# A change to a kernel

A Trainium2 kernel in Tile for eight cores. Each change is traced through the code before it is run; then its result is given, and at the end why.

## The inputs

From the reference program:

~~~python
kernel_name = 'mk_audio_tower_d1_tok_audfeat2048_r4_898000'
~~~

The reference program's inputs, by name, type and shape, before any split over the cores:

~~~text
x: bfloat16 [64, 750, 1]
L0_tok_W: bfloat16 [512, 128]
L0_tok_b: bfloat16 [512]
L0_attn_Wq: bfloat16 [512, 2048]
L0_attn_bq: bfloat16 [2048]
L0_attn_Wk: bfloat16 [512, 2048]
L0_attn_bk: bfloat16 [2048]
L0_attn_Wv: bfloat16 [512, 2048]
L0_attn_bv: bfloat16 [2048]
L0_attn_Wo: bfloat16 [2048, 512]
L0_attn_bo: bfloat16 [512]
L0_ffn_gate_w: bfloat16 [2816, 512]
L0_ffn_down_w: bfloat16 [512, 1408]
L0_ffn_gate_norm_w: bfloat16 [512]
L0_ffn_down_norm_w: bfloat16 [1408]
~~~

## The kernel

This version passes the check below.

~~~python
import concourse.bass as bass
from concourse import mybir
from concourse.libnrt import CoreAddress
from concourse.replica_groups import get_dma_mask_from_physical, logical_to_physical_core_id
BF = mybir.dt.bfloat16
F16 = mybir.dt.float16
F32 = mybir.dt.float32
ALU = mybir.AluOpType
ACT = mybir.ActivationFunctionType
AX = mybir.AxisListType
AXES = ("core_a", "core_b", "hbm")
NB = 8
T = 10
D = 512
H = 16
INTER = 1408
GC = 352
DC = 64
NEG = -1.0e30
SCALE = 1.0 / (128.0 ** 0.5)
M16 = 1536.0
M32 = 12582912.0
EPS = 1e-5
def input_shard_spec():
    return {
        "x": (AXES, None, None),
        "L0_attn_Wq": (None, AXES),
        "L0_attn_Wk": (None, AXES),
        "L0_attn_Wv": (None, AXES),
        "L0_attn_bv": (AXES,),
        "L0_attn_Wo": (AXES, None),
        "L0_ffn_gate_w": (AXES, None),
        "L0_ffn_down_w": (AXES, None),
    }
def kernel(tc, ins, outs):
    nc = tc.nc
    ET = mybir.EngineType
    with (
        tc.sbuf_pool(name="sb", bufs=1) as sb,
        tc.psum_pool(name="pf", bufs=1) as pf,
        tc.psum_pool(name="ps", bufs=4) as ps,
        tc.manual_schedule(engines={ET.PE, ET.Activation, ET.DVE, ET.Pool, ET.SP}),
    ):
        body(tc, nc, ins, outs, sb, pf, ps)
def body(tc, nc, ins, outs, sb, pf, ps):
    vec, act, pe, pool = nc.vector, nc.scalar, nc.tensor, nc.gpsimd
    out = outs[0].rearrange("b t d -> (b t) d")
    def bank(shape, dt=F32):
        return ps.tile(shape, dt, name="bank", tag="bank")
    def tile(shape, dt, name):
        return sb.tile(shape, dt, name=name)
    def row(name):
        return ins[name].rearrange("(o n) -> o n", o=1)
    def mm(o, lhsT, rhs, start, stop=True):
        pe.matmul(o, lhsT, rhs, start=start, stop=stop, skip_group_check=True)
    x8 = tile([NB, 750], BF, "x8")
    W = tile([128, 4, 128], BF, "W")
    bcol = tile([128, 4], BF, "bcol")
    bb = tile([2, 512], BF, "bb")
    wq = tile([128, 4, 256], BF, "wq")
    wk = tile([128, 4, 256], BF, "wk")
    gw = tile([128, 3, 512], BF, "gw")
    dwa = tile([64, 4, 256], BF, "dwa")
    dwb = tile([64, 4, 96], BF, "dwb")
    wv = tile([128, 4, 256], BF, "wv")
    wo = tile([128, 2, 512], BF, "wo")
    cbq = tile([128, 8, 256], BF, "cbq")
    cbk = tile([128, 8, 256], BF, "cbk")
    cv4 = tile([128, 2, 4], BF, "cv4")
    nc.vector.memset(cv4[:], 0.0)
    g1 = tile([96, 512], BF, "g1")
    g2a = tile([4, 256], BF, "g2a")
    g2m = tile([1, 4, 96], BF, "g2m")
    ld = nc.sync.dma_start
    act.dma_start(out=wq[:], in_=ins["L0_attn_Wq"].rearrange("(c d) n -> d c n", d=128))
    ld(out=W[:], in_=ins["L0_tok_W"].rearrange("(c d) p -> d c p", d=128))
    act.dma_start(out=bb[0:1, :], in_=row("L0_tok_b"))
    ld(out=x8[:], in_=ins["x"].rearrange("b s o -> b (s o)"))
    ld(out=bcol[:], in_=ins["L0_tok_b"].rearrange("(c d) -> d c", d=128))
    ld(out=gw[:, 0:2, :], in_=ins["L0_ffn_gate_w"][0:256, :].rearrange("(c d) n -> d c n", c=2))
    ld(out=gw[0:96, 2, :], in_=ins["L0_ffn_gate_w"][256:352, :])
    for t, n in ((wk, "L0_attn_Wk"), (wv, "L0_attn_Wv")):
        for c in range(2):
            sel = slice(2 * c, 2 * c + 2)
            ld(out=t[:, sel, :], in_=ins[n].rearrange("(c d) n -> d c n", c=4)[:, sel, :])
    ld(out=cv4[:].rearrange("p h j -> p (h j)")[:, 1:8:6], in_=ins["L0_attn_bv"].rearrange("(h d) -> d h", d=128))
    ld(out=bb[1:2, :], in_=row("L0_attn_bo"))
    act.preload_act_table(ACT.Exp)
    fillsrc = tile([128, 512], BF, "fillsrc")
    vec.memset(fillsrc[:], 0.0)
    mean_w = tile([128, 128], BF, "mean_w")
    vec.memset(mean_w[:], 1.0 / 512.0)
    ones = tile([2, 128], BF, "ones")
    vec.memset(ones[:], 1.0)
    ones32 = tile([128, 128], F32, "ones32")
    vec.memset(ones32[:], 1.0)
    wsum = tile([128, 4], F32, "wsum")
    vec.memset(wsum[:], 0.0)
    PT96 = tile([128, 3, 32], BF, "PT96")
    vec.memset(PT96[:], 0.0)
    PT80 = tile([128, 96], BF, "PT80")
    vec.memset(PT80[:], 0.0)
    st2 = tile([96, 2], F32, "st2")
    vec.memset(st2[:], 1.0)
    m16 = tile([128, 1], F32, "m16")
    vec.memset(m16[:], M16)
    nm16 = tile([128, 1], F32, "nm16")
    vec.memset(nm16[:], -M16)
    UT = [tile([128, 4, 96], BF, "UT%d" % i) for i in range(4)]
    for u in UT:
        vec.memset(u[:, :, 90:96], 0.0)
    wT = tile([32, 96], BF, "wT")
    vec.memset(wT[:, 90:96], 0.0)
    R2 = tile([128, 90], BF, "R2")
    st2b = tile([96, 4, 32], BF, "st2b")
    vec.memset(st2b[:], 0.0)
    irep = tile([96, 32], F32, "irep")
    Pblk = tile([96, 3, 128], BF, "Pblk")
    vec.memset(Pblk[:], 0.0)
    onesb = tile([128, 1], BF, "onesb")
    vec.memset(onesb[:], 1.0)
    ident = tile([128, 128], BF, "ident")
    pool.memset(ident[:], 1.0)
    pool.affine_select(out=ident[:], in_=ident[:], pattern=[[-1, 128]], compare_op=ALU.is_equal,
                       fill=0.0, base=0, channel_multiplier=1)
    dTp = pf.tile([128, 11, DC], BF, name="dTp")
    LB = [pf.tile([128, 512], F32, name="LB%d" % i) for i in range(2)]
    L = [b[0:96, 0:256].rearrange("p (h t) -> p h t", h=8) for b in LB]
    h2f = pf.tile([128, 512], F32, name="h2")
    h2 = h2f[0:96, :]
    H = [h2f[0:96, 0:256], LB[0][0:96, 256:512]]
    def warm(b, n):
        for _ in range(n):
            mm(b[0:96, 0:256], mean_w[:, 0:96], fillsrc[:, 0:256], True)
    Mq = tile([128, 256], BF, "Mq")
    Mk = tile([128, 256], BF, "Mk")
    cqrow = tile([128, 256], BF, "cqrow")
    ckrow = tile([128, 256], BF, "ckrow")
    Mqall = tile([128, 8, 256], BF, "Mqall")
    Mkall = tile([128, 8, 256], BF, "Mkall")
    wsgall = tile([128, 8, 3], F32, "wsgall")
    wsdall = tile([128, 8, 1], F32, "wsdall")
    Mvo = [tile([128, 512], BF, "Mvo%d" % i) for i in range(2)]
    Mvoall = [tile([128, 8, n], BF, "Mvoall%d" % i) for i, n in enumerate((512, 256, 256))]
    E4 = tile([4, 512], BF, "E4")
    Eall = tile([32, 512], BF, "Eall")
    gT = [tile([128, 4, n], BF, "gT%d" % i) for i, n in enumerate((256, 96))]
    gall = [tile([128, 8, 4, 256], BF, "gall0"), tile([128, 4, 8, 96], BF, "gall1")]
    dT = tile([128, 11, DC], BF, "dT")
    dall = tile([128, 8, 11, DC], BF, "dall")
    finall = [tile([80, 8, n], BF, "finall%d" % i) for i, n in enumerate((256, 256))]
    shared = [Mqall[:], Mkall[:], cbq[0:97:32], cbk[0:97:32], wsgall[:], wsdall[:], Mvoall[0][:], Mvoall[1][:], Mvoall[2][:], Eall[:],
              gall[0][:], gall[1][:], dall[:], finall[0][:], finall[1][:]]
    with tc.collective(replica_groups=[list(range(8))], shared_outs=shared, sems=len(shared)) as cc:
        used = []
        def gather(dst, src, pat="R p f -> S p R f"):
            i = len(used)
            used.append(i)
            inc = cc.remote_dma_broadcast_einops(dst, src, remote_sem=cc.sems[i], repeat=pat)
            return lambda: cc.wait_inc(cc.sems[i], inc, acquire=[dst])
        ld(out=cbq[1:98:32], in_=ins["L0_attn_bq"].rearrange("(o r n) -> o r n", o=1, r=8).to_broadcast([4, 8, 256]))
        ld(out=cbk[1:98:32], in_=ins["L0_attn_bk"].rearrange("(o r n) -> o r n", o=1, r=8).to_broadcast([4, 8, 256]))
        phalf = tile([128, 1], F32, "phalf")
        pool.memset(phalf[:], 0.5)
        mhalf = tile([128, 1], F32, "mhalf")
        pool.memset(mhalf[:], -0.5)
        mone = tile([128, 1], F32, "mone")
        pool.memset(mone[:], -1.0)
        w32 = tile([96, 8, 2, 2], BF, "w32")
        pool.memset(w32[:], 1.0)
        ident16 = tile([128, 128], F16, "ident16")
        pool.tensor_copy(ident16[:], ident[:])
        identf = tile([96, 96], F32, "identf")
        pool.tensor_copy(identf[:], ident[0:96, 0:96])
        repl = tile([32, 3, 32], BF, "repl")
        pool.tensor_copy(repl[:], ident[0:32, 0:32].unsqueeze(1).to_broadcast([32, 3, 32]))
        mask0 = tile([32, 32], BF, "mask0")
        pool.memset(mask0[:], NEG)
        for k in range(T):
            pool.affine_select(out=mask0[:], in_=mask0[:], pattern=[[-1, 32]], compare_op=ALU.not_equal,
                               fill=0.0, base=-3 * k, channel_multiplier=1)
        maskh = tile([32, 8, 32], BF, "maskh")
        pool.tensor_copy(maskh[:], mask0[:].unsqueeze(1).to_broadcast([32, 8, 32]))
        warm(h2, 8)
        mps = bank([128, 128])
        for c in range(4):
            mm(mps[:], mean_w[:], W[:, c, :], c == 0, c == 3)
        Wc = tile([128, 4, 129], BF, "Wc")
        for c in range(2):
            sel = slice(2 * c, 2 * c + 2)
            vec.tensor_tensor(out=Wc[:, sel, 0:128], in0=W[:, sel, :], in1=mps[:].unsqueeze(1).to_broadcast([128, 2, 128]),
                              op=ALU.subtract)
        wtp = bank([128, 4, 128], BF)
        for c in range(4):
            pe.transpose(wtp[:, c, :], W[:, c, :], ident[:])
        WT = tile([128, 512], BF, "WT")
        act.copy(WT[:], wtp[:].rearrange("p c d -> p (c d)"))
        xt = bank([128, T, NB], BF)
        for n in range(T):
            pe.transpose(xt[:, n, :], x8[:, 64 * n:64 * n + 128], ident[0:NB, 0:NB])
        vec.tensor_copy(PT96[:, 0:2, 0:30].rearrange("p g (n b) -> p g n b", b=3),
                        xt[:, :, 0:6].rearrange("p n (g b) -> p g n b", g=2))
        vec.tensor_copy(PT96[:, 2, 0:30].rearrange("p (n b) -> p n b", b=3)[:, :, 0:2], xt[:, :, 6:8])
        act.copy(PT80[:, 0:80].rearrange("p (b n) -> p n b", b=NB), xt[:])
        mq = bank([128, 256])
        for c in range(4):
            mm(mq[:], Wc[:, c, 0:128], wq[:, c, :], c == 0, c == 3)
        mpb = LB[1][:, 0:1]
        for c in range(4):
            mm(mpb, mean_w[:], bcol[:, c:c + 1], c == 0, c == 3)
        act.copy(Mq[:], mq[:])
        wait_Mq = gather(Mqall[:], Mq[:])
        mm(h2, PT96[:].rearrange("p g t -> p (g t)"), WT[:], True, False)
        mm(h2, ones[0:1, 0:96], bb[0:1, :], False)
        def w_abs(r):
            vec.tensor_reduce(out=wsum[:, r:r + 1], in_=gw[:, r, :], axis=AX.X, op=ALU.add, apply_absolute_value=True)
        w_abs(0)
        vec.tensor_tensor(out=Wc[:, :, 128], in0=bcol[:], in1=mpb.to_broadcast([128, 4]), op=ALU.subtract)
        st = tile([96, 6], F32, "st")
        vec.bn_stats(out=st[:], in_=h2)
        mv1 = tile([96, 2], F32, "mv1")
        vec.bn_aggr(out=mv1[:], in_=st[:])
        vec.tensor_scalar(out=mv1[:, 1:2], in0=mv1[:, 1:2], scalar1=EPS, scalar2=None, op0=ALU.add)
        rstd = st2[:, 0:1]
        mk = bank([128, 256])
        for c in range(4):
            mm(mk[:], Wc[:, c, 0:128], wk[:, c, :], c == 0, c == 3)
        act.copy(Mk[:], mk[:])
        wait_Mk = gather(Mkall[:], Mk[:])
        pool.tensor_tensor(out=st2[:, 0:1], in0=mv1[:, 1:2], in1=mhalf[0:96, :], op=ALU.pow)
        w_abs(1)
        cqp = bank([128, 256])
        for c in range(4):
            mm(cqp[:], Wc[:, c, 128:129].to_broadcast([128, 128]), wq[:, c, :], c == 0)
        act.copy(cqrow[:], cqp[:])
        wait_cq = gather(cbq[0:97:32], cqrow[0:97:32])
        mvT = tile([128, 2, 128], BF, "mvT")
        def mv_mm(h):
            mv = bank([128, 129])
            for c in range(4):
                mm(mv[:], wv[:, c, 128 * h:128 * h + 128], Wc[:, c, :], c == 0, c == 3)
            act.copy(mvT[:, h, :], mv[:, 0:128])
            act.copy(cv4[:, h, 2 * h:2 * h + 1], mv[:, 128:129])
        mv_mm(0)
        mv_mm(1)
        ptok = bank([96, 128], BF)
        pe.transpose(ptok[:], PT96[:].rearrange("p g t -> p (g t)"), ident[:])
        ckp = bank([128, 256])
        for c in range(4):
            mm(ckp[:], Wc[:, c, 128:129].to_broadcast([128, 128]), wk[:, c, :], c == 0)
        act.copy(ckrow[:], ckp[:])
        Pn = tile([96, 128], BF, "Pn")
        vec.tensor_scalar(out=Pn[:], in0=ptok[:], scalar1=rstd, scalar2=None, op0=ALU.mult)
        pool.tensor_copy(wo[0:96, 0, 0:1], Pn[:, 0:1])
        for h in range(2):
            ld(out=wo[:, h, :], in_=ins["L0_attn_Wo"][128 * h:128 * h + 128, :])
        wait_ck = gather(cbk[0:97:32], ckrow[0:97:32])
        gabs = tile([96, 512], BF, "gabs")
        act.activation(out=gabs[:], in_=gw[0:96, 2, :], func=ACT.Abs, accum_out=wsum[0:96, 2:3])
        wait_wsg = gather(wsgall[:], wsum[:, 0:3])
        pool.memset(dwa[:, 0, 0:1], 0.0)
        pool.memset(dwb[:, 0, 0:1], 0.0)
        dwd = ins["L0_ffn_down_w"].rearrange("p (r n) -> p r n", r=4)
        ld(out=dwa[:], in_=dwd[:, :, 0:256])
        ld(out=dwb[:], in_=dwd[:, :, 256:352])
        ld(out=g1[:], in_=row("L0_ffn_gate_norm_w").to_broadcast([96, 512]))
        g2d = ins["L0_ffn_down_norm_w"].rearrange("(r n) -> r n", r=4)
        ld(out=g2a[:], in_=g2d[:, 0:256])
        ld(out=g2m[:], in_=g2d[:, 256:352].unsqueeze(0))
        bones = tile([96, 3, 32], BF, "bones")
        pool.memset(bones[:], 1.0)
        pool.affine_select(out=bones[:], in_=bones[:], pattern=[[-32, 3], [0, 32]], compare_op=ALU.is_ge,
                           fill=0.0, base=0, channel_multiplier=1)
        pool.affine_select(out=bones[:], in_=bones[:], pattern=[[32, 3], [0, 32]], compare_op=ALU.is_ge,
                           fill=0.0, base=31, channel_multiplier=-1)
        pool.memset(finall[0][:, 1:8, :], 0.0)
        vec.tensor_copy(st2b[:, :, 0:2], st2[:].unsqueeze(1).to_broadcast([96, 4, 2]))
        pnp = bank([128, 96], BF)
        pe.transpose(pnp[:], Pn[:], ident[0:96, 0:96])
        PnT = tile([128, 90], BF, "PnT")
        vec.tensor_copy(PnT[:].rearrange("p (g t) -> p g t", g=3), pnp[:].rearrange("p (g t) -> p g t", g=3)[:, :, 0:30])
        r2p = bank([128, 96], BF)
        pe.transpose(r2p[:], st2b[:].rearrange("p q j -> p (q j)"), ident[0:96, 0:96])
        vec.tensor_copy(R2[:].rearrange("p (g t) -> p g t", g=3), r2p[:].rearrange("p (g t) -> p g t", g=3)[:, :, 0:30])
        vec.tensor_reduce(out=irep[:], in_=ident[0:96, 0:96].rearrange("p (g j) -> p j g", g=3), axis=AX.X, op=ALU.add)
        dg = tile([96, 32], BF, "dg")
        vec.tensor_scalar(out=dg[:], in0=irep[:], scalar1=rstd, scalar2=None, op0=ALU.mult)
        for g in range(3):
            vec.tensor_copy(Pblk[32 * g:32 * g + 32, g, :], Pn[32 * g:32 * g + 32, :])
        def mean_abs(wait, allt, n, name, P, sp):
            wait()
            k = allt.shape[1] * allt.shape[2]
            sp = sp[:, 0:k]
            pe.matmul(sp, ones32[:, 0:P], allt[:].rearrange("p r j -> p (r j)"), start=True, stop=True, skip_group_check=True)
            junk = tile([P, k], F32, name + "j")
            m = tile([P, 1], F32, name + "m")
            act.activation(out=junk[:], in_=sp, func=ACT.Identity, scale=1.0 / n, accum_out=m[:])
            inv = tile([P, 1], F32, name + "i")
            pool.tensor_scalar(out=m[:], in0=m[:], scalar1=EPS, scalar2=None, op0=ALU.max)
            pool.tensor_tensor(out=inv[:], in0=m[:], in1=mone[0:P, :], op=ALU.pow)
            return m, inv
        warm(LB[0], 2)
        wait_Mq()
        Q = tile([128, 3, 160, 3], BF, "Q")
        K = tile([128, 2, 8, 90], BF, "K")
        Qv = Q[:].rearrange("p g (n k) b -> p k (g n) b", k=16)
        qb = [bank([128, 4, 90]) for _ in range(4)]
        for blk in range(16):
            mm(qb[blk // 4][:, blk % 4, :], Mqall[:, blk // 2, 128 * (blk % 2):128 * (blk % 2) + 128], PnT[:], blk % 4 == 0, False)
        wait_cq()
        for k in range(4):
            for b4 in range(4):
                r, o = 2 * b4 + k // 2, 128 * (k % 2)
                mm(qb[b4][:, k, :], cbq[32 * b4:32 * b4 + 2, r, o:o + 128], R2[32 * b4:32 * b4 + 2, :], False)
        for b4 in range(4):
            src = qb[b4][:].rearrange("p k (m b) -> p k m b", b=3)
            (vec.tensor_copy, act.copy)[b4 % 2](Qv[:, 4 * b4:4 * b4 + 4], src)
        wait_Mk()
        kb = [b[:, 0:360].rearrange("p (k n) -> p k n", k=4) for b in (LB[0], LB[1], h2f)] + [bank([128, 4, 90])]
        for b4 in range(4):
            for k in range(4):
                mm(kb[b4][:, k, :], Mkall[:, 4 * (b4 % 2) + k, 128 * (b4 // 2):128 * (b4 // 2) + 128], PnT[:], k == 0, False)
        wait_ck()
        for k in range(4):
            for b4 in range(4):
                mm(kb[b4][:, k, :], cbk[32 * b4:32 * b4 + 2, 4 * (b4 % 2) + k, 128 * (b4 // 2):128 * (b4 // 2) + 128],
                   R2[32 * b4:32 * b4 + 2, :], False)
        def k_ev(b4, e):
            e(K[:, b4 // 2, 4 * (b4 % 2):4 * (b4 % 2) + 4, :], kb[b4][:])
        k_ev(0, vec.tensor_copy)
        k_ev(1, act.copy)
        wait_Mvo, mvb = [], []
        def mvo(h):
            b = bank([128, 512])
            mm(b[:], mvT[:, h, :], wo[:, h, :], True)
            mvb.append(b)
        def mvo_ev(h):
            act.copy(Mvo[h][:], mvb[h][:])
        def mvo_ag(k):
            src = Mvo[0][:] if k == 0 else Mvo[1][:, 256 * (k - 1):256 * k]
            wait_Mvo.append(gather(Mvoall[k][:], src))
        mvo(0)
        mvo_ev(0)
        mvo_ag(0)
        k_ev(2, vec.tensor_copy)
        k_ev(3, act.copy)
        wmg, wig = mean_abs(wait_wsg, wsgall, 2.0 * INTER * D, "g", 128, bank([128, 512]))
        gq = tile([128, 3, 512], F16, "gq")
        def blk(a, b, k):
            if k < 8:
                return a[:, k % 4, 128 * (k // 4):128 * (k // 4) + 128]
            return b.rearrange("p r n -> p (r n)")[:, 128 * (k - 8):128 * (k - 8) + 128]
        for i in range(2):
            if i:
                for kc in range(11):
                    pe.transpose(dTp[:, kc, :], blk(dwa[:], dwb[:], kc), ident[0:64, 0:64])
            mm(L[i], repl[:].rearrange("p g j -> p (g j)"), maskh[:], True, False)
            for r in range(8):
                h = 2 * r + i
                for g in range(3):
                    mm(L[i][32 * g:32 * g + 30, r, 0:30], Q[:, g, h * T:h * T + T, :].rearrange("p t b -> p (t b)"),
                       K[:, i, r, 30 * g:30 * g + 30], False)
        mx = tile([96, 2, 8], F32, "mx")
        Ds = [tile([96, 4, 32], F32, "Ds%d" % i) for i in range(4)]
        Ex = [tile([96, 4, 32], BF, "Ex%d" % i) for i in range(4)]
        sm = tile([96, 2, 8], F32, "sm")
        A = [tile([96, 4, 32], BF, "A%d" % i) for i in range(4)]
        AT = [tile([96, 4, 32], BF, "AT%d" % i) for i in range(4)]
        wtmp = tile([96, 2, 8, 32], F32, "wtmp")
        wred = tile([96, 2, 8], F32, "wred")
        rbc = tile([96, 32], BF, "rbc")
        ub = [None] * 4
        wait_g = [None, None]
        vt, ac = vec.tensor_copy, act.copy
        def sl(ch):
            return ch // 2, slice(4 * (ch % 2), 4 * (ch % 2) + 4)
        def s_exp(ch):
            i, s = sl(ch)
            vec.tensor_reduce(out=mx[:, i, s], in_=L[i][:, s, :], axis=AX.X, op=ALU.max)
            vec.tensor_tensor(out=Ds[ch][:], in0=L[i][:, s, :], in1=mx[:, i, s].unsqueeze(2).to_broadcast([96, 4, 32]), op=ALU.subtract)
            act.activation(out=Ex[ch][:], in_=Ds[ch][:], func=ACT.Exp, scale=SCALE)
        def s_norm(ch):
            i, s = sl(ch)
            vec.tensor_reduce(out=sm[:, i, s], in_=Ex[ch][:], axis=AX.X, op=ALU.add)
            vec.reciprocal(out=sm[:, i, s], in_=sm[:, i, s])
            (pool if ch < 3 else vec).tensor_tensor(out=A[ch][:], in0=Ex[ch][:], op=ALU.mult,
                                                    in1=sm[:, i, s].unsqueeze(2).to_broadcast([96, 4, 32]))
        def s_t(ch):
            vec.transpose(out=AT[ch][:].rearrange("p h t -> p (h t)"), in_=A[ch][:].rearrange("p h t -> p (h t)"))
        def s_w(ch):
            i, s = sl(ch)
            pool.tensor_tensor(out=wtmp[:, i, s], in0=A[ch][:], in1=rbc[:].unsqueeze(1).to_broadcast([96, 4, 32]), op=ALU.mult)
        def u_mm(ch):
            ub[ch] = bank([128, 3, 4, 30])
            for g in range(3):
                mm(ub[ch][:, g], Pblk[:, g, :], AT[ch][:, :, 0:30].rearrange("p h (n b) -> p h b n", b=3), g == 0)
        def u_ev(ch, parts):
            lo = 0
            for e, n in parts:
                e(UT[ch][:, lo:lo + n, 0:90].rearrange("p h (g j) -> p h g j", g=3),
                  ub[ch][:, :, lo:lo + n, :].rearrange("p g h j -> p h g j"))
                lo += n
        def o_mm(ch, ks=range(4), half=None):
            i, s = sl(ch)
            for k in ks:
                if half is None:
                    for j in range(2):
                        mm(H[j], UT[ch][:, k, :], Mvoall[0][:, s.start + k, 256 * j:256 * j + 256], False, False)
                else:
                    mm(H[half], UT[ch][:, k, :], Mvoall[1 + half][:, s.start + k, :], False, False)
        def w_red(i):
            vec.tensor_reduce(out=wred[:, i], in_=wtmp[:, i], axis=AX.X, op=ALU.add)
            vec.tensor_copy(w32[:, :, i, 0], wred[:, i, :])
        gtp = [None, None]
        def gate_t(j):
            gtp[j] = bank([128, 4, (256, 96)[j]], F16)
            for kc in range(4):
                for b in range(2):
                    if j == 0:
                        pe.transpose(gtp[0][:, kc, 128 * b:128 * b + 128], gq[:, b, kc * 128:kc * 128 + 128], ident16[:])
                    elif b == 0:
                        pe.transpose(gtp[1][:, kc, :], gq[0:96, 2, kc * 128:kc * 128 + 128], ident16[0:96, 0:96])
        def gate_ev(j):
            act.activation(out=gT[j][:], in_=gtp[j][:], func=ACT.Sign, bias=nm16[:])
        def gate_ag(j):
            wait_g[j] = gather(gall[j][:], gT[j][:], ("R p c f -> S p R c f", "R p c f -> S p c R f")[j])
        def gate_q(lo, n, P=128):
            pool.tensor_scalar(out=gq[0:P, lo:lo + n, :], in0=gw[0:P, lo:lo + n, :], scalar1=wig[0:P, :], scalar2=M16,
                               op0=ALU.mult, op1=ALU.add)
        gate_q(0, 1)
        s_exp(0)
        mvo(1)
        e4 = bank([4, 512])
        for h in range(2):
            mm(e4[:], cv4[:, h, :], wo[:, h, :], h == 0, h == 1)
        fb = bank([128, 512])
        rbp = fb[0:96, 0:32]
        mm(rbp, bones[:].rearrange("p g j -> p (g j)"), dg[:], True)
        s_exp(1)
        mvo_ev(1)
        for j in range(2):
            js = slice(256 * j, 256 * j + 256)
            mm(H[j], PT80[:], WT[:, js], True, False)
            mm(H[j], ones[:, 0:96], bb[:, js], False, False)
        s_norm(0)
        gate_q(1, 1)
        mvo_ag(1)
        mvo_ag(2)
        s_exp(2)
        act.copy(rbc[:], rbp)
        act.copy(E4[:], e4[:])
        s_t(0)
        s_norm(1)
        wait_E = gather(Eall[:], E4[:], "R p f -> S (R p) f")
        gate_q(2, 1, 96)
        u_mm(0)
        u_ev(0, [(ac, 4)])
        gate_t(0)
        s_exp(3)
        s_t(1)
        s_norm(2)
        s_w(0)
        u_mm(1)
        u_ev(1, [(ac, 4)])
        gate_ev(0)
        wait_Mvo[0]()
        o_mm(0)
        dabs = tile([128, 11, DC], BF, "dabs")
        act.activation(out=dabs[:], in_=dTp[:], func=ACT.Abs, accum_out=wsum[:, 3:4])
        s_norm(3)
        s_t(2)
        s_t(3)
        s_w(1)
        s_w(2)
        w_red(0)
        o_mm(1, range(2))
        u_mm(2)
        u_ev(2, [(vt, 4)])
        u_mm(3)
        u_ev(3, [(ac, 4)])
        o_mm(1, range(2, 4))
        s_w(3)
        wait_wsd = gather(wsdall[:], wsum[:, 3:4])
        gate_ag(0)
        w_red(1)
        wait_Mvo[1]()
        o_mm(2, half=0)
        wmd, wid = mean_abs(wait_wsd, wsdall, 1.0 * INTER * D, "d", 128, bank([128, 512]))
        o_mm(3, half=0)
        wtp2 = bank([32, 96], BF)
        pe.transpose(wtp2[:], w32[:].rearrange("p r i j -> p (r i j)"), ident[0:96, 0:96])
        vec.tensor_copy(wT[:, 0:90].rearrange("p (g b n) -> p g b n", g=3, b=3),
                        wtp2[:].rearrange("p (g t) -> p g t", g=3)[:, :, 0:30].rearrange("p g (n b) -> p g b n", b=3))
        wait_E()
        mm(H[0], wT[:], Eall[:, 0:256], False)
        st3 = tile([96, 2, 6], F32, "st3")
        vec.bn_stats(out=st3[:, 0], in_=H[0])
        wait_Mvo[2]()
        o_mm(2, half=1)
        mm(H[1], wT[:], Eall[:, 256:512], False)
        o_mm(3, half=1)
        vec.bn_stats(out=st3[:, 1], in_=H[1])
        dz = tile([128, 11, DC], F16, "dz")
        act.activation(out=dz[:], in_=dTp[:], func=ACT.Identity, scale=wid[:], bias=m16[:])
        gate_t(1)
        gate_ev(1)
        act.activation(out=dT[:], in_=dz[:], func=ACT.Sign, bias=nm16[:])
        act.preload_act_table(ACT.Silu)
        pool.memset(finall[1][:, 1:8, :], 0.0)
        wmgc = tile([96, 1], F32, "wmgc")
        pool.tensor_scalar(out=wmgc[:], in0=wmg[0:96, :], scalar1=EPS / 127.0, scalar2=None, op0=ALU.mult)
        m2 = tile([96, 2], F32, "m2")
        vec.bn_aggr(out=m2[:], in_=st3[:])
        y1 = tile([96, 512], F32, "y1")
        for j in range(2):
            js = slice(256 * j, 256 * j + 256)
            vec.scalar_tensor_tensor(out=y1[:, js], in0=H[j], scalar=m2[:, 0:1], in1=g1[:, js], op0=ALU.subtract, op1=ALU.mult)
        K1 = (EPS / 127.0) ** 2
        q1c = tile([96, 1], F32, "q1c")
        pool.tensor_scalar(out=q1c[:], in0=m2[:, 1:2], scalar1=(1.0 + EPS) * K1, scalar2=EPS * EPS * K1, op0=ALU.mult, op1=ALU.add)
        pool.tensor_tensor(out=q1c[:], in0=q1c[:], in1=mhalf[0:96, :], op=ALU.pow)
        wq1 = tile([96, 1], F32, "wq1")
        pool.tensor_scalar(out=wq1[:], in0=q1c[:], scalar1=wmgc[:], scalar2=1.0 / 127.0, op0=ALU.mult, op1=ALU.mult)
        gate_ag(1)
        wait_d = gather(dall[:], dT[:], "R p c f -> S p R c f")
        a1 = tile([96, 1], F32, "a1")
        vec.tensor_reduce(out=a1[:], in_=y1[:], axis=AX.X, op=ALU.max, apply_absolute_value=True)
        ag = tile([96, 1], F32, "ag")
        f1 = tile([96, 1], F32, "f1")
        ra1 = tile([96, 1], F32, "ra1")
        vec.reciprocal(out=ra1[:], in_=a1[:])
        vec.scalar_tensor_tensor(out=ag[:], in0=a1[:], scalar=wq1[:], in1=wmgc[:], op0=ALU.mult, op1=ALU.max)
        vec.scalar_tensor_tensor(out=f1[:], in0=ra1[:], scalar=127.0, in1=q1c[:], op0=ALU.mult, op1=ALU.min)
        xq = tile([96, 512], F16, "xq")
        xT = tile([128, 4, 96], BF, "xT")
        gcp = bank([128, 11])
        for b in range(2):
            mm(gcp[:, 4 * b:4 * b + 4], g2a[:, 128 * b:128 * b + 128], ident[0:4, 0:4], b == 0)
        for m in range(3):
            mm(gcp[:, 8 + m:9 + m], g2m[:].rearrange("o r q -> o (r q)")[:, 128 * m:128 * m + 128], ones[0:1, 0:1], False)
        warm(LB[1], 17)
        agp = bank([128, 96])
        pe.matmul(agp[:], ag[:].to_broadcast([96, 128]), identf[:], start=True, stop=True, skip_group_check=True)
        agb = tile([128, 96], F32, "agb")
        act.copy(agb[:], agp[:])
        g2c = tile([128, 11], F32, "g2c")
        act.copy(g2c[:], gcp[:])
        g2f = tile([128, 11, 80], BF, "g2f")
        act.copy(g2f[:], gcp[:].unsqueeze(2).to_broadcast([128, 11, 80]))
        warm(LB[1], 1)
        xp = []
        for j in range(2):
            js = slice(256 * j, 256 * j + 256)
            vec.tensor_scalar(out=xq[:, js], in0=y1[:, js], scalar1=f1[:], scalar2=M16, op0=ALU.mult, op1=ALU.add)
            xp.append(bank([128, 2, 96], F16))
            for c in range(2):
                pe.transpose(xp[j][:, c, :], xq[:, 256 * j + 128 * c:256 * j + 128 * c + 128], ident16[0:96, 0:96])
        for j in range(2):
            vec.scalar_tensor_tensor(out=xT[:, 2 * j:2 * j + 2, :], in0=xp[j][:], scalar=-M16,
                                     in1=agb[:].unsqueeze(1).to_broadcast([128, 2, 96]), op0=ALU.add, op1=ALU.mult)
        hh = tile([128, 11, 80], BF, "hh")
        y2 = tile([128, 11, 80], BF, "y2")
        sq = tile([128, 11, 80], BF, "sq")
        mxv = tile([128, 3, 80], BF, "mxv")
        h2s = tile([96, 512], F32, "h2s")
        for j in range(2):
            act.copy(h2s[:, 256 * j:256 * j + 256], H[j])
        stages = ((0, 2), (2, 3), (5, 3), (8, 2), (10, 1))
        sgs, yps = [None] * 5, [None] * 5
        ssq = h2f[0:80, 0:1]
        def g_mm(st_):
            k0, n = stages[st_]
            if k0 in (0, 8):
                wait_g[k0 // 8]()
            pp = []
            for u in range(2):
                p = bank([128, n, 80])
                for c in range(4):
                    for i in range(n):
                        k = k0 + i
                        mm(p[:, i, :], blk(gall[0][:, 4 * u:4 * u + 4, c, :], gall[1][:, c, 4 * u:4 * u + 4, :], k), xT[:, c, 0:80], c == 0 and i == 0, c == 3)
                if u == 0:
                    sgs[st_] = tile([128, n, 80], F32, "sg%d" % st_)
                    act.activation(out=sgs[st_][:], in_=p[:], func=ACT.Silu)
                yps[st_] = p
        def g_sel(st_):
            return slice(stages[st_][0], stages[st_][0] + stages[st_][1])
        def g_hh(st_):
            vec.tensor_tensor(out=hh[:, g_sel(st_), :], in0=sgs[st_][:], in1=yps[st_][:], op=ALU.mult)
        def g_sq(st_):
            act.activation(out=sq[:, g_sel(st_), :], in_=hh[:, g_sel(st_), :], func=ACT.Square)
        def g_y(st_, e=vec):
            sel = (slice(None), g_sel(st_), slice(None))
            e.tensor_tensor(out=y2[sel], in0=hh[sel], in1=g2f[sel], op=ALU.mult)
        def g_ss(st_):
            for i in range(stages[st_][1]):
                k = stages[st_][0] + i
                mm(ssq, sq[:, k, :], onesb[:], k == 0, k == 10)
        def g_mx(i, lo, hi):
            vec.tensor_reduce(out=mxv[:, i, :], in_=y2[:, lo:hi, :].rearrange("p k t -> p t k"), axis=AX.X, op=ALU.max,
                              apply_absolute_value=True)
        g_mm(0)
        g_mm(1)
        g_hh(0)
        g_sq(0)
        g_y(0)
        g_mx(0, 0, 2)
        g_mm(2)
        g_hh(1)
        g_sq(1)
        g_y(1, pool)
        g_ss(0)
        g_mm(3)
        g_hh(2)
        g_mx(1, 2, 5)
        g_ss(1)
        g_y(2, pool)
        g_mm(4)
        g_sq(2)
        g_hh(3)
        g_sq(3)
        vec.tensor_tensor(out=mxv[:, 0, :], in0=mxv[:, 0, :], in1=mxv[:, 1, :], op=ALU.max)
        g_hh(4)
        g_sq(4)
        g_ss(2)
        g_mx(2, 5, 8)
        vec.tensor_tensor(out=y2[:, 8:11, :], in0=hh[:, 8:11, :], in1=g2f[:, 8:11, :], op=ALU.mult)
        vec.tensor_tensor(out=mxv[:, 0, :], in0=mxv[:, 0, :], in1=mxv[:, 2, :], op=ALU.max)
        g_ss(3)
        g_ss(4)
        mt = bank([80, 4, 128], BF)
        for i, v in enumerate((y2[:, 8, :], y2[:, 9, :], y2[:, 10, :], mxv[:, 0, :])):
            pe.transpose(mt[:, i, :], v, ident[:])
        warm(LB[1], 8)
        vpre = tile([80, 1], F32, "vpre")
        K2 = (EPS / 127.0) ** 2
        vec.tensor_scalar(out=vpre[:], in0=ssq, scalar1=K2 / INTER, scalar2=EPS * K2, op0=ALU.mult, op1=ALU.add)
        pwi = tile([80, 1], F32, "pwi")
        pool.tensor_tensor(out=pwi[:], in0=vpre[:], in1=mhalf[0:80, :], op=ALU.pow)
        a2 = tile([80, 1], F32, "a2")
        vec.tensor_reduce(out=a2[:], in_=mt[:], axis=AX.XY, op=ALU.max, apply_absolute_value=True)
        f2 = tile([80, 1], F32, "f2")
        vec.reciprocal(out=a2[:], in_=a2[:])
        vec.scalar_tensor_tensor(out=f2[:], in0=a2[:], scalar=127.0, in1=pwi[:], op0=ALU.mult, op1=ALU.min)
        fbc = bank([128, 80])
        pe.matmul(fbc[:], f2[:].to_broadcast([80, 128]), identf[0:80, 0:80], start=True, stop=True, skip_group_check=True)
        warm(LB[1], 5)
        hT = tile([128, 11, 80], BF, "hT")
        hs = tile([128, 11, 80], F32, "hs")
        ops = [bank([80, 256]), bank([80, 256])]
        fbs = tile([128, 80], F32, "fbs")
        def q_s(lo, hi, e=vec, fb=fbc):
            e.tensor_tensor(out=hs[:, lo:hi, :], in0=y2[:, lo:hi, :], in1=fb[:].unsqueeze(1).to_broadcast([128, hi - lo, 80]),
                              op=ALU.mult)
        def q_r(lo, hi):
            vec.tensor_scalar(out=hT[:, lo:hi, :], in0=hs[:, lo:hi, :], scalar1=M32, scalar2=-M32, op0=ALU.add, op1=ALU.add)
        def d_mm(j, lo, hi):
            for c in range(lo, hi):
                mm(ops[j][:], hT[:, c, :], dall[:, 4 * j:4 * j + 4, c, :], c == 0, c == 10)
        q_s(0, 1)
        q_s(1, 3)
        q_r(0, 1)
        q_r(1, 3)
        q_s(3, 5)
        q_s(5, 7)
        act.copy(fbs[:], fbc[:])
        q_s(9, 11, pool, fbs)
        q_r(3, 5)
        q_r(5, 7)
        q_s(7, 9)
        q_r(7, 9)
        q_r(9, 11)
        wait_d()
        ad = tile([80, 1], F32, "ad")
        rf2 = tile([80, 1], F32, "rf2")
        wmdc = tile([80, 1], F32, "wmdc")
        vec.tensor_scalar(out=wmdc[:], in0=wmd[0:80, :], scalar1=EPS / 127.0, scalar2=None, op0=ALU.mult)
        vec.reciprocal(out=rf2[:], in_=f2[:])
        vec.tensor_scalar(out=ad[:], in0=rf2[:], scalar1=pwi[:], scalar2=wmdc[:], op0=ALU.mult, op1=ALU.mult)
        d_mm(0, 0, 3)
        d_mm(1, 0, 3)
        d_mm(0, 3, 11)
        ov = out.rearrange("(r i) d -> i r d", r=8)
        for j in range(2):
            if j:
                d_mm(1, 3, 11)
            vec.scalar_tensor_tensor(out=finall[j][:, 0, :], in0=ops[j][:], scalar=ad[:],
                                     in1=h2s[0:80, 256 * j:256 * j + 256], op0=ALU.mult, op1=ALU.add)
        base = len(used)
        for arm in tc.SwitchCoreId([mybir.EngineType.Pool]):
            rank = arm.logical % 8
            def phys(r):
                return logical_to_physical_core_id(arm.logical - rank + r, arm.node_id_4)
            if rank == 0:
                inc = sum(get_dma_mask_from_physical(phys(r), phys(0)).bit_count() for r in range(1, 8))
                for j in range(2):
                    cc.wait_inc(cc.sems[base + j], inc, acquire=[finall[j][:, 1:8, :]])
            else:
                to = CoreAddress.from_physical(phys(0))
                mask = get_dma_mask_from_physical(phys(rank), phys(0))
                for j in range(2):
                    cc.remote_dma(finall[j][:, rank, :], finall[j][:, 0, :], remote_sem=cc.sems[base + j],
                                  pid=to.pnc, routing_id=to.rid, dma_engine_mask=mask)
        for j in range(2):
            (nc.sync, nc.scalar)[j].dma_start(out=ov[:, :, 256 * j:256 * j + 256], in_=finall[j][:])
~~~

## The check

Each version is built for the chip and then run in the instruction-level simulator with its race detector on. The run must end, and the outputs must be finite and agree with the reference within bounds. A version can fail by a data race, a semaphore race, a deadlock, NaN or inf, wrong values, a read of memory that it has not written, or a refusal by the build. The simulator fills memory that was never written with NaN and refuses most reads of bytes that still belong to an earlier tile. Tile gives a tile its slot at its first write; tiles of one tag take their slots in the order in which the code first writes them, while other ready work may be reordered; a deadlock over slots is found when the kernel is built.

## Change 1, to the kernel above

~~~diff
--- before.py
+++ after.py
@@ -56,7 +56,9 @@
     x8 = tile([NB, 750], BF, "x8")
     W = tile([128, 4, 128], BF, "W")
     bcol = tile([128, 4], BF, "bcol")
-    bb = tile([2, 512], BF, "bb")
+    bb = tile([1, 512], BF, "bb")
+    Eb = tile([34, 512], BF, "Eb")
+    Eall = Eb[0:32, :]
     wq = tile([128, 4, 256], BF, "wq")
     wk = tile([128, 4, 256], BF, "wk")
     gw = tile([128, 3, 512], BF, "gw")
@@ -84,7 +86,7 @@
             sel = slice(2 * c, 2 * c + 2)
             ld(out=t[:, sel, :], in_=ins[n].rearrange("(c d) n -> d c n", c=4)[:, sel, :])
     ld(out=cv4[:].rearrange("p h j -> p (h j)")[:, 1:8:6], in_=ins["L0_attn_bv"].rearrange("(h d) -> d h", d=128))
-    ld(out=bb[1:2, :], in_=row("L0_attn_bo"))
+    ld(out=Eb[33:34, :], in_=row("L0_attn_bo"))
     act.preload_act_table(ACT.Exp)
     fillsrc = tile([128, 512], BF, "fillsrc")
     vec.memset(fillsrc[:], 0.0)
@@ -109,8 +111,8 @@
     UT = [tile([128, 4, 96], BF, "UT%d" % i) for i in range(4)]
     for u in UT:
         vec.memset(u[:, :, 90:96], 0.0)
-    wT = tile([32, 96], BF, "wT")
-    vec.memset(wT[:, 90:96], 0.0)
+    wT = tile([34, 96], BF, "wT")
+    vec.memset(wT[:], 1.0)
     R2 = tile([128, 90], BF, "R2")
     st2b = tile([96, 4, 32], BF, "st2b")
     vec.memset(st2b[:], 0.0)
@@ -143,7 +145,6 @@
     Mvo = [tile([128, 512], BF, "Mvo%d" % i) for i in range(2)]
     Mvoall = [tile([128, 8, n], BF, "Mvoall%d" % i) for i, n in enumerate((512, 256, 256))]
     E4 = tile([4, 512], BF, "E4")
-    Eall = tile([32, 512], BF, "Eall")
     gT = [tile([128, 4, n], BF, "gT%d" % i) for i, n in enumerate((256, 96))]
     gall = [tile([128, 8, 4, 256], BF, "gall0"), tile([128, 4, 8, 96], BF, "gall1")]
     dT = tile([128, 11, DC], BF, "dT")
@@ -267,6 +268,7 @@
         g2d = ins["L0_ffn_down_norm_w"].rearrange("(r n) -> r n", r=4)
         ld(out=g2a[:], in_=g2d[:, 0:256])
         ld(out=g2m[:], in_=g2d[:, 256:352].unsqueeze(0))
+        pool.tensor_copy(Eb[32:33, :], bb[0:1, :])
         bones = tile([96, 3, 32], BF, "bones")
         pool.memset(bones[:], 1.0)
         pool.affine_select(out=bones[:], in_=bones[:], pattern=[[-32, 3], [0, 32]], compare_op=ALU.is_ge,
@@ -434,6 +436,7 @@
         for h in range(2):
             mm(e4[:], cv4[:, h, :], wo[:, h, :], h == 0, h == 1)
         fb = bank([128, 512])
+        warm(fb, 2)
         rbp = fb[0:96, 0:32]
         mm(rbp, bones[:].rearrange("p g j -> p (g j)"), dg[:], True)
         s_exp(1)
@@ -441,7 +444,6 @@
         for j in range(2):
             js = slice(256 * j, 256 * j + 256)
             mm(H[j], PT80[:], WT[:, js], True, False)
-            mm(H[j], ones[:, 0:96], bb[:, js], False, False)
         s_norm(0)
         gate_q(1, 1)
         mvo_ag(1)
@@ -451,7 +453,7 @@
         act.copy(E4[:], e4[:])
         s_t(0)
         s_norm(1)
-        wait_E = gather(Eall[:], E4[:], "R p f -> S (R p) f")
+        wait_E = gather(Eall, E4[:], "R p f -> S (R p) f")
         gate_q(2, 1, 96)
         u_mm(0)
         u_ev(0, [(ac, 4)])
@@ -482,22 +484,23 @@
         s_w(3)
         wait_wsd = gather(wsdall[:], wsum[:, 3:4])
         gate_ag(0)
+        pool.memset(finall[1][:, 1:8, :], 0.0)
         w_red(1)
         wait_Mvo[1]()
         o_mm(2, half=0)
-        wmd, wid = mean_abs(wait_wsd, wsdall, 1.0 * INTER * D, "d", 128, bank([128, 512]))
-        o_mm(3, half=0)
         wtp2 = bank([32, 96], BF)
         pe.transpose(wtp2[:], w32[:].rearrange("p r i j -> p (r i j)"), ident[0:96, 0:96])
-        vec.tensor_copy(wT[:, 0:90].rearrange("p (g b n) -> p g b n", g=3, b=3),
+        vec.tensor_copy(wT[0:32, 0:90].rearrange("p (g b n) -> p g b n", g=3, b=3),
                         wtp2[:].rearrange("p (g t) -> p g t", g=3)[:, :, 0:30].rearrange("p g (n b) -> p g b n", b=3))
+        o_mm(3, half=0)
         wait_E()
-        mm(H[0], wT[:], Eall[:, 0:256], False)
+        mm(H[0], wT[:], Eb[:, 0:256], False)
         st3 = tile([96, 2, 6], F32, "st3")
         vec.bn_stats(out=st3[:, 0], in_=H[0])
+        wmd, wid = mean_abs(wait_wsd, wsdall, 1.0 * INTER * D, "d", 128, bank([128, 512]))
         wait_Mvo[2]()
         o_mm(2, half=1)
-        mm(H[1], wT[:], Eall[:, 256:512], False)
+        mm(H[1], wT[:], Eb[:, 256:512], False)
         o_mm(3, half=1)
         vec.bn_stats(out=st3[:, 1], in_=H[1])
         dz = tile([128, 11, DC], F16, "dz")
@@ -506,7 +509,6 @@
         gate_ev(1)
         act.activation(out=dT[:], in_=dz[:], func=ACT.Sign, bias=nm16[:])
         act.preload_act_table(ACT.Silu)
-        pool.memset(finall[1][:, 1:8, :], 0.0)
         wmgc = tile([96, 1], F32, "wmgc")
         pool.tensor_scalar(out=wmgc[:], in0=wmg[0:96, :], scalar1=EPS / 127.0, scalar2=None, op0=ALU.mult)
         m2 = tile([96, 2], F32, "m2")
~~~

### Trace

1. The diff, in order.
 - `bb` shrinks to [1, 512]. `Eb` [34, 512] is new, and `Eall = Eb[0:32, :]` becomes a view.
 - The `L0_attn_bo` load goes to `Eb[33:34, :]`.
 - `wT` becomes [34, 96], fully memset to 1.0.
 - The separate `Eall` tile goes.
 - `pool.tensor_copy(Eb[32:33, :], bb[0:1, :])` is added.
 - `warm(fb, 2)` is added before `rbp`.
 - The ones/bb matmul into `H[j]` is removed.
 - `gather(Eall, E4[:], ...)` replaces `Eall[:]`.
 - The memset of `finall[1][:, 1:8, :]` moves up.
 - `wtp2` now comes before `mean_abs` "d" and before `o_mm(3, half=0)`.
 - The two `wT` matmuls contract over 34 rows.

2. `bb` with one row: do any readers still use row 1? The remaining uses are the load `bb[0:1, :]`, `mm(h2, ones[0:1, 0:96], bb[0:1, :], False)` and the new copy. The only two-row reader, `ones[:, 0:96], bb[:, js]`, is deleted. `ones` stays [2, 128] and is read as `ones[0:1, ...]`. No out-of-range index remains.

3. Who writes each row of `Eb` before `mm(H[0], wT[:], Eb[:, 0:256], False)`? Rows 0 to 31 come from the gather: rank r sends 4 rows to 4r..4r+3, so rank 0 fills 0..3, rank 4 fills 16..19 and rank 7 fills 28..31. Row 32 comes from the Pool copy of `bb[0:1, :]`, which holds `L0_tok_b`. Row 33 comes from the SP load. All 34 rows are covered over 512 columns.
 The Pool and DMA writes are local accesses to the same tile under the same name, so Tile orders them before the PE read. The remote rows are ordered by `wait_E()`, whose `acquire=[dst]` is `Eb[0:32, :]`, an overlap with the matmul operand. Covered.

4. Could the local writes to rows 32 and 33 race with remote writes? Peers write partitions 0 to 31 only, and the byte ranges are disjoint. The load of row 33 is traced before the collective opens and also gives `Eb` its slot, so the address is fixed before any peer writes. `shared` lists `Eall[:]`, a slice of a view with unchanged shape [32, 512], at the same index. Fifteen entries stay, so semaphore indices do not shift; the gather calls also keep their order. Closed.

5. Legality of the new operands. The Pool copy reads partition 0 and writes partition 32, both quadrant starts, in SBUF and in bf16. The Trainium skill's GPSIMD page warns that one Q7 core may read stale bytes that another core wrote in a preceding Pool instruction; here the source was written by a DMA and the consumer is PE, both with semaphores, so the warning does not bite. The load to partition 33 is a DMA, which needs no quadrant start. The matmul has K=34, M=96, N=256, both operands from partition 0, and output at partition 0 of one bank. Legal.

6. `wT` contents. `vec.memset(wT[:], 1.0)` sets everything; then `wT[0:32, 0:90]` is overwritten from `wtp2`, on the same engine and the same tile, so ordered. Rows 32 and 33 stay 1.0 over 96 columns, giving 1·tok_b + 1·bo in every token row. That equals the removed product, added once per `H[j]`.
 Columns 90 to 95 of rows 0 to 31 were 0.0 and are now 1.0. Token rows 90 to 95 thus get the sum of the 32 Eall rows plus the biases. Can that leak? Statistics and `a1` are per partition. `agp` multiplies `ag` by `identf`, where only a NaN or inf row would spread; the values are finite. `xT[:, c, 0:80]` and `h2s[0:80, ...]` drop them. No output effect.

7. Accumulation flags after removing the bias matmul. `mm(H[j], PT80[:], WT[:, js], True, False)` still opens each group with start. H[0] is `h2f` columns 0..255 and H[1] is `LB[0]` columns 256..511. All 256 columns of each have their bits set for partitions 0..95, so `o_mm` and the `wT` matmul add. The start in `LB[0]` clears bits only, not the finished `L[0]` data in columns 0..255, which the Trainium skill's PSUM page states. Unharmed.

8. `warm(fb, 2)`: two start=True matmuls write `fb[0:96, 0:256]`, then the `rbp` matmul writes `fb[0:96, 0:32]` with start True. It is the same tile and the same PE order. `act.copy(rbc[:], rbp)` follows the `rbp` write. `mean_w` and `fillsrc` are long written. `fb` still takes its slot after `e4`. No new bank.

9. Slots of tag "bank", bufs=4. Order near the move: gtp0, ub1, ub2, ub3, then wtp2, the `mean_abs` bank, gtp1. Formerly the `mean_abs` bank was before wtp2. wtp2 needs one of the earlier four free: gtp0 is freed by `gate_ev(0)`, long before. The `mean_abs` bank can take ub1's, freed by `u_ev(1)` on Activation. gtp1 can take ub2's, freed by `u_ev(2)` on DVE. None of these frees depends on later PE work. No cycle.

10. Could engine queues wait in a circle? PE now runs o_mm(2, half 0), the wtp2 transpose, o_mm(3, half 0), the H[0] matmul and then `mean_abs`. The transpose needs `w_red(1)` on DVE, which needs `s_w(3)` on Pool, earlier in Pool order than the gathers. `wait_E` needs E gathers sent by every core before `u_mm(0)`; `wait_wsd` needs gathers sent before `gate_ag(0)`. Pool's `m`/`inv` ops wait on PE and Activation, but every gather that PE needs up to there is already issued. `wid` is produced before `dz` reads it. DVE's first `bn_stats` precedes no producer of PE's `mean_abs`. No circle.

11. H[0] finality: `o_mm(3, half=0)` still precedes the H[0] matmul, and `bn_stats` reads after it. PE then writes the `mean_abs` bank and H[1] in `LB[0]`, both different banks from `h2f`. No collision.

12. The `finall[1]` memset, now after `gate_ag(0)` and still before `gate_ag(1)` and the dall gather. Peers send to `finall[1]` only after `wait_d`, which needs core 0's dall send; that send follows the memset in Pool code. Earlier placement keeps that chain. Own writes use `[:, 0, :]`, disjoint.

13. Weighing: every suspicion closed. The riskiest access is the 34-row read of `Eb`, mixing remote, Pool and DMA rows; `wait_E()` with its acquire of rows 0..31, plus Tile's tracking of the two local writes, closes it. The residual doubt is how the collective treats a shared tile partly written before entry. A pass is forecast.

Verdict before the run: it passes the check (chance of passing: 86 in 100).

### Result

The version passed the check.

## Why change 1 passed

A near version failed with a data race:

~~~text
concourse.bass_interp.WorkerRaceCondition: Worker process crashed during simulation: 1 (exit code 1)
Worker 1 raised bass_rust.RaceCondition: Multi-core race on finall1_204: prior op issued by core 0, current op issued by core 2 (detected on core 0)
WRITE(finall1_204) without proper synchronization with prior op WRITE(finall1_204) which is core 0 Pool instruction #54, but this WRITE is only synchronized with core 0 Pool instructions through #52.
Prior Instruction I-718 :  PL Memset out=[dt.bfloat16@finall1_204_set+256:[[2048, 80], [1, 1792]]] mode=Const constant=0  update:S[Pool_88]++1 layer=timed_kernel
[cut]
~~~

From that version to this one:

~~~diff
--- before.py
+++ after.py
@@ -485,4 +485,5 @@
         wait_wsd = gather(wsdall[:], wsum[:, 3:4])
         gate_ag(0)
+        pool.memset(finall[1][:, 1:8, :], 0.0)
         w_red(1)
         wait_Mvo[1]()
@@ -525,5 +526,4 @@
         gate_ag(1)
         wait_d = gather(dall[:], dT[:], "R p c f -> S p R c f")
-        pool.memset(finall[1][:, 1:8, :], 0.0)
         a1 = tile([96, 1], F32, "a1")
         vec.tensor_reduce(out=a1[:], in_=y1[:], axis=AX.X, op=ALU.max, apply_absolute_value=True)
~~~

The easiest place to break is the moved `pool.memset(finall[1][:, 1:8, :], 0.0)`. It is a local write on core 0 into a buffer that ranks 1 to 7 write through `cc.remote_dma(finall[j][:, rank, :], ...)`. Core 0's later `cc.wait_inc` orders only core 0's own accesses. So the memset must be ordered before something each peer waits for.

That is the dall gather. A peer's final send reads `finall[j][:, 0, :]`, computed by `d_mm` from `dall`, which needs `wait_d` and so core 0's dT.

In the passing code the memset follows `gate_ag(0)`, ahead of `mean_abs` "d" on Pool. That Pool work makes `wid`, which `dz` reads, `dT` reads `dz`, and the gather sends `dT`. The memset therefore lies behind the data each peer awaits (the `wid` link is read from the code).

The near version had the memset just after `wait_d = gather(dall[:], dT[:], ...)`. Its message says core 2's write was synchronized with core 0 Pool instructions only "through #52", while the memset was #54. That fits a chain ending at the gather. The rule comes from that message and the code; the pre-change kernel's memset also stood before `gate_ag(1)` and the dall gather, though after the Pool work that makes `wid`.

The 34-row read of `Eb` is covered by `wait_E()` on rows 0 to 31 and by tracked local writes to rows 32 and 33.

On a chip. No chip run of this version is shown, and a pass in the simulator leaves that open.

The trace in hindsight. The forecast was right. Step 12 decided it: it named the dall send and `wait_d` as the link between the memset and the peers' sends. It rested on Pool code order; the second link, from Pool's `wid` through `dz` to `dT`, was not traced.

Step 10 is false where it puts `s_w(3)` "earlier in Pool order than the gathers": it precedes the wsd gather and `gate_ag(0)` there, but follows the Mvo and E gathers in the code. The no-cycle conclusion survives.

The pass settles, for the simulator, step 13's doubt about a shared tile partly written before the collective is entered: row 33 of `Eb` is loaded before entry, outside the shared rows 0 to 31.

To carry over. When moving a local write to a buffer that peers later write remotely, check that it stays ordered before the send whose arrival lets those peers start, by a wait or a chain such as the one from `wid` through `dz` to `dT`, and not by code order alone; the receiver's own `wait_inc` does not order it against their writes.
